# A change to a kernel

A Trainium2 kernel in raw Bass. Each change is traced through the code before it is run; then its result is given, and at the end why.

## The inputs

From the reference program:

~~~python
kernel_name = 'mk_flamingo_gated_d1_seqx_r4_4e4fe0'
~~~

The reference program's inputs, by name, type and shape:

~~~text
x: float32 [2, 1024, 256]
ctx_768: float32 [2, 64, 192]
g_xattn: float32 [1]
g_ffn: float32 [1]
L0_xattn_g_x: float32 [256]
L0_xattn_b_x: float32 [256]
L0_xattn_g_c: float32 [192]
L0_xattn_b_c: float32 [192]
L0_xattn_Wq: float32 [256, 1024]
L0_xattn_Wk: float32 [192, 1024]
L0_xattn_Wv: float32 [192, 1024]
L0_xattn_Wo: float32 [1024, 256]
L0_ffn_router_w: float32 [256, 8]
L0_ffn_router_b: float32 [8]
L0_ffn_w1: float32 [8, 256, 512]
L0_ffn_b1: float32 [8, 512]
L0_ffn_w2: float32 [8, 512, 256]
L0_ffn_b2: float32 [8, 256]
L0_ffn_sw1: float32 [2, 256, 512]
L0_ffn_sb1: float32 [2, 512]
L0_ffn_sw2: float32 [2, 512, 256]
L0_ffn_sb2: float32 [2, 256]
~~~

## The kernel

This version passes the check below. Parts that the changes do not touch are left out, as marked.

~~~python
import numpy as np
import concourse.bass as bass
from concourse import mybir
from contextlib import ExitStack
F32 = mybir.dt.float32
F32R = mybir.dt.float32r
I32 = mybir.dt.int32
U32 = mybir.dt.uint32
ALU = mybir.AluOpType
ACT = mybir.ActivationFunctionType
AX = mybir.AxisListType
P = 128
BATCH, SEQ, D = 2, 1024, 256
TOK = BATCH * SEQ
NT = TOK // P
TPB = SEQ // P
KD = D // P
# ... lines 18 to 21 left out
E, S, HID = 8, 2, 512
HC = HID // P
SHC = S * HC
TOPK = 2
SLOT_TILES = TOK * TOPK // P + E - 1
SLOTS = SLOT_TILES * P
SUB = 256
TPS = SUB // P
NSUB = TOK // SUB
EARLY = 6
PAIRS = SHC // 2
# ... lines 33 to 37 left out
GROUPS = ((0, 4), (4, 8), (8, NT))
LEAD = 4
ROW = D + 1
# ... lines 41 to 43 left out
def build(nc, x, ctx, g_xattn, g_ffn, g_x, b_x, g_c, b_c, Wq, Wk, Wv, Wo,
          router_w, router_b, w1, b1, w2, b2, sw1, sb1, sw2, sb2, out):
    st = ExitStack()
    with st:
# ... lines 48 to 54 left out
        y_tok = nc.dram_tensor("y_tok", [TOPK * TOK + SLOTS, D], F32, kind="Internal").ap()
        HT_WORDS, W_WORDS, SW_WORDS = SHC * SUB, E * HC * D, S * KD * HID
        AT_X = 0
        AT_COLS = AT_X + NT * D
        AT_Y = AT_COLS + 2 * KD * SUB
        AT_YT = AT_Y + NT * ROW
        AT_W = AT_YT + KD * TOK
        AT_SW = AT_W + 2 * W_WORDS
# ... lines 63 to 69 stand in the diff
        def at_words(name, shape, word, dt=F32):
            return nc.alloc_sbuf_tensor_at(name, shape, dt, offset=origin + 4 * word)
        def split(name, shape, hi_word, lo_word):
            return (at_words(name + "_hi", shape, hi_word, F32R), at_words(name + "_lo", shape, lo_word, F32R))
        xs_all = at_words("xs_all", [P, NT, D], AT_X)
        y_all = at_words("y_all", [P, NT, ROW], AT_Y)
        yT = at_words("yT", [P, NT, KD, P], AT_YT)
        A_WORDS = BATCH * KD * HJ
        A = split("A", [P, BATCH, KD, HJ], AT_W, AT_W + A_WORDS)
        VW = split("VW", [P, BATCH, NPAIR, D], AT_W + 2 * A_WORDS, AT_W + 3 * A_WORDS)
# ... lines 80 to 86 stand in the diff
        sw2_s = [v[:, SW_WORDS:].rearrange("p (m n) -> p m n", m=SHC) for v in sw_s]
        wk_sb = at_words("wk_sb", [P, KC, INNER], AT_Y)
        wv_sb = at_words("wv_sb", [P, KC, INNER], AT_Y + KC * INNER)
        wq_sb = at_words("wq_sb", [P, KD, INNER], AT_YT)
        wo_sb = at_words("wo_sb", [P, NPAIR, D], AT_YT + KD * INNER)
# ... lines 92 to 101 left out
        assert end <= AT_W + 4 * A_WORDS
        (Eb0, Eb1, half_sum, zbuf, xn_raw, xn_hi, xn_lo, pt_hi, pt_lo, ybuf, yTb, vbd), scratch = row_of(AT_STEP, [
            ("Eb0", [P, H, CTX], F32), ("Eb1", [P, H, CTX], F32), ("half_sum", [P, H, CTX // 2], F32),
            ("zbuf", [P, 2, D], F32), ("xn_raw", [P, 2, KD, P], F32), ("xn_hi", [P, 2, KD, P], F32R),
            ("xn_lo", [P, 2, KD, P], F32R), ("pt_hi", [P, NPAIR, P], F32R), ("pt_lo", [P, NPAIR, P], F32R),
            ("ybuf", [P, 2, D], F32), ("yTb", [P, 2, KD, P], F32), ("vbd", [P, NPAIR, BATCH, P], F32)])
        Eb = (Eb0, Eb1)
        NVEC, NCVEC = SHC + 2 * KD + E * HC, 2 * KC
        PADT, PADE = NT // 2, E // 2
        (zero_row, vec_rows, cvec_rows, b2_rows, st1, ones, before, iota_e_i, iota_tile_i, iota_slot_i, iota_e, iota_tile, iota_slot,
         oh, chosen, run_t0, run_t1, run_e0, run_e1, full_tile, tiles_e, start_e, tot, place, picked, pos_f, passed,
         emap_f, dif, ex, den), end = row_of(scratch, [
             ("zero_row", [P, ROW], F32), ("vec_rows", [NVEC, P], F32), ("cvec_rows", [NCVEC, CK], F32), ("b2_rows", [COPIES * GAP, D], F32),
             ("st1", [P, NT, 6], F32), ("ones", [P, P], F32),
             ("before", [P, P], F32),
             ("iota_e_i", [P, E], I32), ("iota_tile_i", [P, NT], I32), ("iota_slot_i", [P, SLOT_TILES], I32),
             ("iota_e", [P, E], F32), ("iota_tile", [P, NT], F32), ("iota_slot", [P, SLOT_TILES], F32),
             ("oh", [P, TOPK, NT, E], F32), ("chosen", [P, NT, E], F32),
# ... lines 120 to 132 left out
        early = shared_buffers("early", AT_COLS, AT_STEP)
        late = shared_buffers("late", AT_W + W_WORDS, AT_W + W_WORDS + 2 * KD * SUB)
# ... lines 135 to 167 left out
        emap = sb("emap", [P, SLOT_TILES], I32)
# ... lines 169 to 179 left out
        ld_sw, ld_w1, ld_w2 = (sem(n) for n in ("ld_sw", "ld_w1", "ld_w2"))
# ... lines 181 to 201 left out
        sw_hi_ready, sw_ready, w1_hi_ready, w1_ready, w2_hi_ready, w2_dve, w2_pool = (
            sem(n) for n in ("sw_hi_ready", "sw_ready", "w1_hi_ready", "w1_ready", "w2_hi_ready", "w2_dve", "w2_pool"))
        route, chosen_ready, count_psum, dif_ready, ex_ready, pos_ready, routed_all = (
            sem(n) for n in ("route", "chosen_ready", "count_psum", "dif_ready", "ex_ready", "pos_ready", "routed_all"))
        cols_hi, cols_ready, comb_ready, ct_psum, bias_hi, cur_ready, sh_psum, sh_raw, sh_hi, sh_lo, acc_psum, acc_free = (
            sem(n) for n in ("cols_hi", "cols_ready", "comb_ready", "ct_psum", "bias_hi", "cur_ready", "sh_psum", "sh_raw",
                             "sh_hi", "sh_lo", "acc_psum", "acc_free"))
        second_choice, scattered = sem("second_choice"), sem("scattered")
# ... lines 210 to 215 left out
        bias_psum, bias_added = sem("bias_psum"), sem("bias_added")
# ... lines 217 to 221 left out
        y_tok_tiles = y_tok[0:TOPK * TOK, :].rearrange("(k t p) d -> p k t d", k=TOPK, p=P)
        block = st.enter_context(nc.Block())
        def at(t):
            return bass.ds(t, 1)
        def peeled(t):
            return isinstance(t, int)
        STEPS = range(-LEAD, NT + 3)
        LOOP0, LOOP1 = LEAD, NT - LEAD
# ... lines 230 to 232 left out
        def attention(eng, step, before={}):
            for i in range(STEPS.start, LOOP0):
                if i in before:
                    before[i]()
                step(i, i % 2, lambda t: 0 <= t < NT, i)
            with eng.Fori(0, (LOOP1 - LOOP0) // 2) as j:
                for par in range(2):
                    step(LOOP0 + par + j * 2, par, lambda t: True, None)
            for i in range(LOOP1, STEPS.stop):
                if i in before:
# ... lines 243 to 273 stand in the diff
        def _(sp):
            sp.dma_start(ctx_sb[:, :], ctx.rearrange("b j c -> (b j) c")).then_inc(ld_ctx, 16)
            sp.dma_start(wk_sb[0:CK], Wk.rearrange("(k p) n -> p k n", p=CK)).then_inc(ld_k, 16)
# ... lines 277 to 296 left out
            sp.dma_start(x_slot_tiles.rearrange("s p d -> p s d"),
                         zero_row[:, :].unsqueeze(1).broadcast_to([P, SLOT_TILES, ROW])).then_inc(zero_filled, 16)
            sp.wait_ge(o_psum, NT)
            sp.dma_start(w1_raw[:, :, :, :], w1.rearrange("e (k p) n -> p e k n", p=P)).then_inc(ld_w1, 16)
# ... lines 301 to 303 left out
            sp.dma_start(w2_raw[:, :, :, :], w2.rearrange("e (m p) n -> p e m n", p=P)).then_inc(ld_w2, 16)
            sp.wait_ge(scattered, 16 * TOPK * NT)
            sp.wait_ge(sh_lo, EARLY * PAIRS)
# ... lines 307 to 316 left out
            sp.wait_ge(ye_psum, SLOT_TILES)
            sp.wait_ge(y_stored[0], 16 * ((SLOT_TILES + 1) // 2))
            sp.wait_ge(y_stored[1], 16 * (SLOT_TILES // 2))
# ... lines 320 to 323 left out
            with sp.Fori(0, NT // TPS) as t:
                sp.wait_ge(out_ready, t * TPS + TPS)
                tiles = bass.ds(t * TPS, TPS)
                sp.dma_start(out_rows[:, tiles, :], xs_all[:, tiles, :]).then_inc(out_stored, 16)
            sp.wait_ge(out_stored, 16 * NT // TPS)
        @block.gpsimd
        def _(pool):
# ... lines 331 to 346 left out
            nc.gpsimd.iota(iota_slot_i[:, :], [[1, SLOT_TILES]], base=0, channel_multiplier=0).then_inc(counters, 1)
            nc.gpsimd.iota(spare[:, :], [[P, SLOT_TILES]], base=TOPK * TOK, channel_multiplier=1).then_inc(counters, 1)
            nc.gpsimd.memset(comb_cur[:, :, :], 0.0).then_inc(counters, 1)
            nc.gpsimd.memset(zero_row[:, 0:D], 0.0).then_inc(zeros_ready, 1)
            nc.gpsimd.iota(zero_row[:, D:].bitcast(I32), [[1, 1]], base=TOPK * TOK + SLOTS, channel_multiplier=0
                           ).then_inc(zeros_ready, 1)
            def twice(group):
                first, end = GROUPS[group]
# ... lines 355 to 379 left out
            def step(i, par, has, fixed):
                q = 1 - par
                if has(i + 1):
                    pool.wait_ge(exp_ready, i + 2)
                    if fixed is None or i >= 0:
                        pool.wait_ge(sum_ready, i + 1)
                    nc.gpsimd.tensor_tensor(half_sum[:, :, :], Eb[q][:, :, 0:CTX // 2], Eb[q][:, :, CTX // 2:], ALU.add
                                            ).then_inc(half_ready, 1)
                if has(i - 1):
                    pool.wait_ge(mv2_ready, i)
                    nc.gpsimd.tensor_tensor(ve2[:, q:q + 1], mv2[:, q, 1:2], eps_col[:, :], ALU.add).then_inc(ve2_ready, 1)
                    pool.wait_ge(ve2_ready, i)
                    nc.gpsimd.tensor_tensor(r2[:, q:q + 1], ve2[:, q:q + 1], minus_half[:, 0:1], ALU.pow
                                            ).then_inc(r2_ready, 1)
                if has(i + 1):
                    pool.wait_ge(rcp_ready, i + 2)
                    for g in range(2):
                        heads = slice(g * H // 2, (g + 1) * H // 2)
                        nc.gpsimd.tensor_tensor(Eb[q][:, heads, :], Eb[q][:, heads, :],
                                                rinv[:, q, heads].unsqueeze(2).broadcast_to([P, H // 2, CTX]), ALU.mult
                                                ).then_inc(p_ready, 1)
                if has(i + 3):
                    pool.wait_ge(xn_hi_ready, i + 4)
                    nc.gpsimd.tensor_tensor(xn_lo[:, q, :, :], xn_raw[:, q, :, :], xn_hi[:, q, :, :].bitcast(F32),
                                            ALU.subtract).then_inc(xn_ready, 1)
                if fixed in SW_STEPS:
                    for n in SW_STEPS[fixed]:
                        piece = slice(n * SW_PIECE, (n + 1) * SW_PIECE)
                        pool.wait_ge(sw_hi_ready, n + 1)
                        nc.gpsimd.tensor_tensor(sw_s[1][:, piece], sw_raw[:, piece], sw_s[0][:, piece].bitcast(F32),
                                                ALU.subtract).then_inc(sw_ready, 1)
            (cols_h, cols_l), stage, (hT_h, hT_l) = early
            def columns_rest(c):
                pool.wait_ge(cols_hi, c + 1)
                nc.gpsimd.tensor_tensor(cols_l[:, :, :, :], yT[:, c * TPS:(c + 1) * TPS, :, :],
                                        cols_h[:, :, :, :].bitcast(F32), ALU.subtract).then_inc(cols_ready, 1)
            attention(pool, step, {-1: others, NT - 2: first_names, NT - 1: lambda: columns_rest(0)})
            for c in LATER:
                for j in range(PAIRS):
                    pool.wait_ge(sh_hi, c * PAIRS + j + 1)
                    pair = slice(2 * j, 2 * j + 2)
                    nc.gpsimd.tensor_tensor(hT_l[:, pair, :], stage[:, j % 2, :, :], hT_h[:, pair, :].bitcast(F32),
                                            ALU.subtract).then_inc(sh_lo, 1)
                columns_rest(c + 1)
# ... lines 424 to 426 left out
            for k in range(TOPK):
                if k:
                    pool.wait_ge(scattered, 16 * NT)
                    name_rows(k)
                pool.wait_ge(second_choice, k + 1)
# ... lines 432 to 439 stand in the diff
                pool.wait_ge(ye_ready, s + 1)
                nc.gpsimd.indirect_dma_start(y_tok, bass.IndirectOffsetOnAxis(ap=dest[:, s:s + 1], axis=0),
                                             ysl[:, s % 2, :], None).then_inc(y_stored[s % 2], 16)
        @block.scalar
        def _(act):
# ... lines 445 to 449 left out
            for v, n in ((sb1.rearrange("s (m p) -> (s m) p", p=P), SHC), (g_x.rearrange("(k p) -> k p", p=P), KD),
                         (b_x.rearrange("(k p) -> k p", p=P), KD), (b1.rearrange("e (m p) -> (e m) p", p=P), E * HC)):
# ... lines 452 to 455 left out
            nc.scalar.activation(cvec_col[:, :], bank[0][0:CK, 2 * P:2 * P + NCVEC], ACT.Copy).then_inc(cvec_ready, 1)
# ... lines 457 to 460 left out
            def blocks(dst, n, src, scale):
# ... lines 462 to 464 left out
                for a in range(2):
                    rows = slice(a * DH, (a + 1) * DH)
                    nc.scalar.activation(dst[rows, g * 4:(g + 1) * 4, :, a * CTX:(a + 1) * CTX], src[rows],
                                         ACT.Copy, scale=float(scale)).then_inc(kv_ready, 1)
# ... lines 469 to 472 left out
            nc.scalar.activation(vec_col[:, :], bank[7][:, 0:NVEC], ACT.Copy).then_inc(vec_ready, 1)
# ... lines 474 to 481 left out
            def values_out():
                for n in range(2):
                    blocks(vbd, 2 + n, bank[V_BANKS[n]], 1.0)
                for n, (b, c) in enumerate(VW_ORDER):
                    act.wait_ge(vw_psum, n + 1)
                    nc.scalar.activation(VW[0][:, b, c:c + 2, :],
                                         bank[VW_BANKS[n % len(VW_BANKS)]].rearrange("p (c n) -> p c n", c=2),
                                         ACT.Copy).then_inc(vw_hi, 1)
                act.wait_ge(ld_gate, 32)
                nc.scalar.activation(tg[:, :], gate[:, :], ACT.Tanh).then_inc(tg_ready, 1)
            def step(i, par, has, fixed):
# ... lines 493 to 504 left out
                if has(i + 3):
# ... lines 506 to 513 left out
                    nc.scalar.activation(xn_hi[:, q, :, :], xn_raw[:, q, :, :], ACT.Copy).then_inc(xn_hi_ready, 1)
# ... lines 515 to 520 left out
                if has(i - 1):
# ... lines 522 to 525 left out
                    nc.scalar.activation(yTb[:, q, :, :], src, ACT.Copy)
                    nc.scalar.activation(yT[:, at(i - 1), :, :].rearrange("p a k n -> p (a k) n"), src, ACT.Copy
                                         ).then_inc(yt_ready, 1)
                    nc.scalar.activation(y_all[:, at(i - 1), 0:D].rearrange("p a d -> p (a d)"), ybuf[:, q, :], ACT.Copy
                                         ).then_inc(y_kept, 1)
                if fixed in SW_STEPS:
                    act.wait_ge(ld_sw, 32)
                    for n in SW_STEPS[fixed]:
                        piece = slice(n * SW_PIECE, (n + 1) * SW_PIECE)
                        nc.scalar.activation(sw_s[0][:, piece], sw_raw[:, piece], ACT.Copy).then_inc(sw_hi_ready, 1)
            def columns(c, buffers):
                nc.scalar.activation(buffers[0][0][:, :, :, :], yT[:, bass.ds(c * TPS, TPS), :, :], ACT.Copy
                                     ).then_inc(cols_hi, 1)
            def shared(c, buffers, pairs=range(PAIRS)):
                _, stage, (hT_h, _) = buffers
                for j in pairs:
                    act.wait_ge(sh_psum, c * PAIRS + (j + 1))
                    if not (peeled(c) and c * PAIRS + j < 2):
                        act.wait_ge(sh_lo, c * PAIRS + (j - 1))
                    for u in range(2):
                        last = nc.scalar.activation(stage[:, j % 2, u, :], bank[2 + j][:, u * SUB:(u + 1) * SUB], ACT.Gelu,
                                                    bias=sb1_col[:, 2 * j + u:2 * j + u + 1])
                    last.then_inc(sh_raw, 1)
                    act.wait_ge(sh_raw, c * PAIRS + (j + 1))
                    nc.scalar.activation(hT_h[:, 2 * j:2 * j + 2, :], stage[:, j % 2, :, :], ACT.Copy).then_inc(sh_hi, 1)
            def first_columns():
                act.wait_ge(yt_ready, TPS)
                columns(0, early)
            attention(act, step, {-2: fold_out, -1: values_out, NT - 2: first_columns,
                                  NT: lambda: shared(0, early, HALVES[0]), NT + 1: lambda: shared(0, early, HALVES[1])})
            act.wait_ge(yt_ready, NT)
            columns(1, early)
            act.wait_ge(dif_ready, 1)
# ... lines 559 to 574 stand in the diff
                                     ).then_inc(xt_hi, 1)
            def output(s, par):
                act.wait_ge(ye_psum, s + 1)
# ... lines 578 to 584 stand in the diff
                    act.wait_ge(h_psum, SLOT_TILES)
                    columns(EARLY, late)
                if not peeled(s) or s >= 2:
                    output(s - 2, par)
                act.wait_ge(ht_psum, s + 1)
                act.wait_ge(b1_ready, s + 1)
                if not peeled(s) or s >= 1:
                    act.wait_ge(ht_lo, s)
                for m in range(HC):
                    last = nc.scalar.activation(hr[:, m, :], bank[4 + par][:, m * P:(m + 1) * P], ACT.Gelu,
                                                bias=b1_cur[:, par, m:m + 1])
# ... lines 596 to 608 stand in the diff
            shared(EARLY, late)
            for c in range(EARLY + 1, NSUB):
                columns(c, late)
                shared(c, late)
        @block.tensor
        def _(pe):
# ... lines 615 to 672 left out
            def step(i, par, has, fixed):
# ... lines 674 to 743 left out
            def hidden(c, buffers, pairs=range(PAIRS)):
                (cols_h, cols_l), _, _ = buffers
                pe.wait_ge(cols_ready, c + 1)
                for j in pairs:
                    if not peeled(c) or c >= 1:
                        pe.wait_ge(sh_raw, (c - 1) * PAIRS + (j + 1))
                    for u in range(2):
                        s, hc = (2 * j + u) // HC, (2 * j + u) % HC
                        n = 0
                        for w_part, x_part in ((sw1_s[0], cols_h), (sw1_s[1], cols_h), (sw1_s[0], cols_l)):
                            for k in range(KD):
                                last = nc.tensor.matmul(bank[2 + j][:, u * SUB:(u + 1) * SUB],
                                                        w_part[:, s, k, hc * P:(hc + 1) * P], x_part[:, :, k, :],
                                                        start=(n == 0), stop=(n == 3 * KD - 1))
                                n += 1
                    last.then_inc(sh_psum, 1)
            def bias_columns(c):
                pe.wait_ge(comb_ready, turn_of(c) + 1)
                for t in range(TPS):
                    last = nc.tensor.transpose(bank[0][0:COPIES * GAP, t * P:(t + 1) * P], comb_cur[:, t, :], ident[:, :])
                last.then_inc(ct_psum, 1)
            def bias_products(c, start, done):
                pe.wait_ge(cur_ready, turn_of(c) + 1)
                for t in range(TPS):
                    nc.tensor.matmul(bank[6 + t][:, 0:D], bias_w[:, t * P:(t + 1) * P], bias_rows[:, :], start=start, stop=True
                                     ).then_inc(done, 1)
            def project(c, buffers, with_bias=True):
                _, _, (hT_h, hT_l) = buffers
                def products(j, h_part, w_parts, start=False, stop=False):
                    for t in range(TPS):
                        for m in (2 * j, 2 * j + 1):
                            for w_part in w_parts:
                                last = nc.tensor.matmul(bank[6 + t][:, 0:D], h_part[:, m, t * P:(t + 1) * P], w_part[:, m, :],
                                                        start=start and m == 2 * j and w_part is w_parts[0],
                                                        stop=stop and m == 2 * j + 1)
                        if stop:
                            last.then_inc(acc_psum, 1)
                pe.wait_ge(acc_free, c * TPS + TPS)
                for j in range(PAIRS):
                    pe.wait_ge(sh_hi, c * PAIRS + (j + 1))
                    products(j, hT_h, sw2_s, start=(j == 0))
                    if j >= 1:
                        pe.wait_ge(sh_lo, c * PAIRS + j)
                        products(j - 1, hT_l, sw2_s[0:1])
                pe.wait_ge(sh_lo, c * PAIRS + PAIRS)
                products(PAIRS - 1, hT_l, sw2_s[0:1], stop=not with_bias)
                if with_bias:
                    bias_products(c, False, acc_psum)
            def hidden_first(half):
                pe.wait_ge(sw_ready, 8)
                hidden(0, early, HALVES[half])
            attention(pe, step, {-2: fold, -1: values, NT: lambda: hidden_first(0), NT + 1: lambda: hidden_first(1)})
            project(0, early, with_bias=False)
            pe.wait_ge(chosen_ready, 1)
            chosen_flat = chosen[:, :, :].rearrange("p t e -> p (t e)")
            nc.tensor.matmul(bank[0][:, 0:P], before[:, :], chosen_flat, start=True, stop=True)
# ... lines 800 to 819 stand in the diff
                    pe.wait_ge(xt_lo, s - 1)
# ... lines 821 to 828 stand in the diff
                n = 0
                for h_part, w_part in ((hr_hi, w2_s[0]), (hr_hi, w2_s[1]), (hr_lo, w2_s[0])):
                    for m in range(HC):
                        last = nc.tensor.matmul(bank[6 + par][:, 0:D], h_part[:, par, m, :],
                                                w_part[:, at(expert), m, :].rearrange("p e n -> p (e n)"),
# ... lines 834 to 841 stand in the diff
                n = 0
                for x_part, w_part in ((xsT_hi, w1_s[0]), (xsT_hi, w1_s[1]), (xsT_lo, w1_s[0])):
                    for k in range(KD):
                        last = nc.tensor.matmul(bank[2 + par][:, :], x_part[:, k, :],
                                                w_part[:, at(expert), k, :].rearrange("p e n -> p (e n)"),
                                                start=(n == 0), stop=(n == 3 * KD - 1))
                        n += 1
                last.then_inc(h_psum, 1)
                if not peeled(s) or s + 1 < SLOT_TILES:
# ... lines 851 to 859 stand in the diff
                for m in range(HC):
# ... lines 861 to 879 stand in the diff
            nc.vector.memset(b2_rows[:, :], 0.0).then_inc(rows_zeroed, 1)
            dve.wait_ge(ld_ctx, 16)
            nc.vector.bn_stats(stc[:, :], ctx_sb[:, :]).then_inc(cst_ready, 1)
# ... lines 883 to 885 left out
            nc.vector.tensor_scalar(cn[:, :], ctx_sb[:, :], mvc[:, 0:1], rc[:, 0:1], ALU.subtract, ALU.mult
                                    ).then_inc(cn_ready, 1)
            def statistics(first, end):
                for t in range(first, end):
# ... lines 890 to 892 left out
            def moments(first, end):
                for t in range(first, end):
# ... lines 895 to 903 left out
            def fold_rest():
                for n in range(8):
# ... lines 906 to 908 left out
                    part = [a[:, :, k, c * P:(c + 2) * P].rearrange("p b (c n) -> p c b n", c=2) for a in A]
                    nc.vector.tensor_tensor(part[1], bank[n % 4 + 1].rearrange("p (c b n) -> p c b n", c=2, b=BATCH),
                                            part[0].bitcast(F32), ALU.subtract).then_inc(fold_lo, 1)
                    statistics(GROUPS[1][0] + n, GROUPS[1][0] + n + 1)
                moments(*GROUPS[1])
            def values_rest():
                statistics(GROUPS[1][0] + 8, NT)
                moments(*GROUPS[2])
                for n, (b, c) in enumerate(VW_ORDER):
                    dve.wait_ge(vw_psum, n + 1)
                    dve.wait_ge(vw_hi, n + 1)
                    nc.vector.tensor_tensor(VW[1][:, b, c:c + 2, :],
                                            bank[VW_BANKS[n % len(VW_BANKS)]].rearrange("p (c n) -> p c n", c=2),
                                            VW[0][:, b, c:c + 2, :].bitcast(F32), ALU.subtract).then_inc(vw_lo, 1)
# ... lines 923 to 937 left out
            def step(i, par, has, fixed):
# ... lines 939 to 947 left out
                if has(i + 4):
# ... lines 949 to 953 left out
                    nc.vector.tensor_scalar(zbuf[:, par, :], xs_all[:, at(t), :].rearrange("p a d -> p (a d)"),
                                            mv1[:, at(t), 0:1].rearrange("p a d -> p (a d)"), r1[:, at(t)],
                                            ALU.subtract, ALU.mult).then_inc(z_ready, 1)
# ... lines 957 to 960 left out
                if has(i):
                    dve.wait_ge(pt_psum, i * 2 + 2)
                    dve.wait_ge(pt_hi_ready, i + 1)
                    nc.vector.tensor_tensor(pt_lo[:, :, :], psum[:, 6 * BANK:8 * BANK].rearrange("p (c n) -> p c n", c=NPAIR),
                                            pt_hi[:, :, :].bitcast(F32), ALU.subtract).then_inc(pt_lo_ready, 1)
# ... lines 966 to 992 left out
                if has(i + 2):
# ... lines 994 to 996 left out
                    nc.vector.tensor_tensor(Eb[par][:, :, :], scores, mx[:, par, :].unsqueeze(2).broadcast_to([P, H, CTX]),
                                            ALU.subtract).then_inc(sub_ready, 1)
# ... lines 999 to 1003 left out
            def columns_rest(c, buffers):
                cols_h, cols_l = buffers[0]
                dve.wait_ge(cols_hi, c + 1)
                nc.vector.tensor_tensor(cols_l[:, :, :, :], yT[:, bass.ds(c * TPS, TPS), :, :],
                                        cols_h[:, :, :, :].bitcast(F32), ALU.subtract).then_inc(cols_ready, 1)
            def hidden_rest(c, j, buffers):
                _, stage, (hT_h, hT_l) = buffers
                dve.wait_ge(sh_hi, c * PAIRS + (j + 1))
                pair = slice(2 * j, 2 * j + 2)
                nc.vector.tensor_tensor(hT_l[:, pair, :], stage[:, j % 2, :, :], hT_h[:, pair, :].bitcast(F32),
                                        ALU.subtract).then_inc(sh_lo, 1)
            def bias_weights(c):
                nc.vector.tensor_copy(
                    comb_cur[:, :, :].rearrange("p t (n e) -> p t n e", n=COPIES)[:, :, :, 0:BIAS_ROWS],
                    comb[:, bass.ds(c * TPS, TPS), :].unsqueeze(2).broadcast_to([P, TPS, COPIES, BIAS_ROWS])
                    ).then_inc(comb_ready, 1)
            def bias_split(c):
                dve.wait_ge(ct_psum, turn_of(c) + 1)
                nc.vector.tensor_copy(bias_w[:, :], bank[0][0:COPIES * GAP, 0:SUB]).then_inc(bias_hi, 1)
                dve.wait_ge(bias_hi, turn_of(c) + 1)
                r = slice(GAP, 2 * GAP)
                nc.vector.tensor_tensor(bias_w[r, :], bank[0][r, 0:SUB], bias_w[r, :].bitcast(F32), ALU.subtract
                                        ).then_inc(cur_ready, 1)
            def add_shared(c, t, done, there=acc_psum):
                dve.wait_ge(there, c * TPS + (t + 1))
                row = xs_all[:, at(c * TPS + t), :].rearrange("p a d -> p (a d)")
                nc.vector.scalar_tensor_tensor(row, bank[6 + t][:, 0:D], half_tg[:, 0:1], row, ALU.mult, ALU.add
                                               ).then_inc(done, 1)
# ... lines 1032 to 1038 left out
            nc.vector.tensor_tensor(dif[:, :], val[:, :, 1], val[:, :, 0], ALU.subtract).then_inc(dif_ready, 1)
# ... lines 1040 to 1067 left out
            link(nc.vector.tensor_tensor(start_e[:, :], ends, tiles_e[:, :], ALU.subtract))
            link(nc.vector.tensor_tensor(place[:, :, :], upto, tot[:, :, :], ALU.subtract))
# ... lines 1070 to 1077 left out
            link(nc.vector.tensor_tensor(passed[:, :, :], iota_slot[:, :].unsqueeze(2).broadcast_to([P, SLOT_TILES, E - 1]),
                                         ends[:, 0:E - 1].unsqueeze(1).broadcast_to([P, SLOT_TILES, E - 1]), ALU.is_ge))
            link(nc.vector.tensor_reduce(emap_f[:, :], passed[:, :, :], AX.X, ALU.add))
            link(nc.vector.tensor_copy(emap[:, :], emap_f[:, :]))
# ... lines 1082 to 1086 left out
            for k in range(TOPK):
                link(nc.vector.tensor_tensor(ohp[:, k, :, :], oh[:, k, :, :],
                                             prob[:, k, :].unsqueeze(2).broadcast_to([P, NT, E]), ALU.mult))
            link(nc.vector.memset(comb[:, :, :], 1.0))
            link(nc.vector.tensor_tensor(place[:, :, :], ohp[:, 0, :, :], ohp[:, 1, :, :], ALU.add))
            nc.vector.tensor_scalar(comb[:, :, 0:E], place[:, :, :], float(S), None, ALU.mult).then_inc(routed_all, 1)
# ... lines 1093 to 1118 stand in the diff
                nc.vector.tensor_tensor(xsT_lo[:, :, :], bank[par][:, 0:D].rearrange("p (k n) -> p k n", k=KD),
                                        xsT_hi[:, :, :].bitcast(F32), ALU.subtract).then_inc(xt_lo, 1)
            def hidden_left(s, par):
# ... lines 1122 to 1129 stand in the diff
                dve.wait_ge(h_psum, s + 1)
                nc.vector.tensor_copy(hs[:, :], bank[2 + par][:, :]).then_inc(h_ready, 1)
                if not peeled(s) or s + 1 < SLOT_TILES:
                    turned(s + 1, 1 - par)
                else:
# ... lines 1135 to 1150 stand in the diff
                    dve.wait_ge(y_loaded[t // GROUP_OUT], 16 * TOPK)
                dve.wait_ge(acc_free, min(t + 1, EARLY * TPS) + 2)
                row = xs_all[:, t, :]
                for k in range(TOPK):
                    if k:
                        dve.wait_ge(first_added, t + 1)
                    last = k == TOPK - 1 and t < LAST * TPS
# ... lines 1158 to 1161 left out
            for c in range(EARLY, NSUB):
                bias_weights(c)
                for j in range(PAIRS):
                    hidden_rest(c, j, late)
                    if j == 1:
                        bias_split(c)
# ... lines 1168 to 1170 left out
                if c < LAST:
                    columns_rest(c + 1, late)
                    for t in range(GROUP_OUT):
                        add_routed(t)
                else:
                    for t in range(GROUP_OUT + PAIRS * PER_PAIR, NT):
                        add_routed(t)
                    dve.wait_ge(both_added, TPS)
                for t in range(TPS):
                    add_shared(c, t, out_ready if c == LAST else acc_free)
# ... lines 1181 to 1198 left out
~~~

## The check

Each version is built for the chip and then run in the instruction-level simulator with its race detector on. The run must end, and the outputs must be finite and agree with the reference within bounds. A version can fail by a data race, a semaphore race, a deadlock, NaN or inf, wrong values, a read of memory that it has not written, or a refusal by the build. The simulator fills memory that was never written with NaN and refuses most reads of bytes that still belong to an earlier tile.

## Change 1, to the kernel above

~~~diff
--- before.py
+++ after.py
@@ -63,7 +63,8 @@
         AT_STEP = AT_SW + 4 * SW_WORDS
         AT_W2 = AT_STEP + 2 * SUB * 2 + 2 * HT_WORDS
         END = AT_W2 + W_WORDS
-        assert AT_COLS + W_WORDS <= AT_YT + EARLY * KD * SUB
+        AT_W2_HI = AT_YT + EARLY * KD * SUB - W_WORDS
+        assert AT_W2_HI >= AT_COLS
         ALIGN = 32
         origin = -(-nc.sbuf_base // ALIGN) * ALIGN
         sb("mapped", [P, END])
@@ -80,7 +81,7 @@
         w1_raw = at_words("w1_raw", [P, E, KD, HID], AT_W)
         w1_s = split("w1", [P, E, KD, HID], AT_W + W_WORDS, AT_W)
         w2_raw = at_words("w2_raw", [P, E, HC, D], AT_W2)
-        w2_s = split("w2", [P, E, HC, D], AT_COLS, AT_W2)
+        w2_s = split("w2", [P, E, HC, D], AT_W2_HI, AT_W2)
         sw_raw = at_words("sw_raw", [P, 2 * SW_WORDS], AT_SW + 2 * SW_WORDS)
         sw_s = split("sw", [P, 2 * SW_WORDS], AT_SW, AT_SW + 2 * SW_WORDS)
         sw1_s = [v[:, 0:SW_WORDS].rearrange("p (s k n) -> p s k n", s=S, k=KD) for v in sw_s]
@@ -243,31 +244,41 @@
                     before[i]()
                 step(i, i % 2, lambda t: 0 <= t < NT, i)
         SW_PIECE = 2 * SW_WORDS // 8
-        SW_STEPS = {-2: (0, 1), -1: (2, 3), 0: (4,), 1: (5,), 2: (6,), 3: (7,)}
-        SPLIT_W1 = 2
-        W1_PER = E // (EARLY - SPLIT_W1)
+        SW_STEPS = {-2: (0, 1, 2, 3), LOOP1: (4,), LOOP1 + 1: (5,), LOOP1 + 2: (6,), LOOP1 + 3: (7,)}
+        SPLIT = 2
+        W1_FIRST, W1_PER = 2, (E - 2) // (EARLY - 2 - SPLIT)
+        W2_EARLY = range(5, 7)
+        W2_SPLIT = (*W2_EARLY, 7, 1, 2, 3, 4, 0)
+        W2_POOL, W2_DVE = (1, 3), (7, 2, 4, 0)
         LATER = (0, 1)
         HALVES = (range(0, PAIRS // 2), range(PAIRS // 2, PAIRS))
         def turn_of(c):
-            return c - len(LATER) if not peeled(c) else EARLY - 1 - len(LATER) + c if c in LATER else c
-        def shared_early(eng, step, biases):
-            with eng.Fori(SPLIT_W1, EARLY - 1) as c:
-                step(c, early, more=True)
-            for c in LATER:
-                biases(c)
-            step(EARLY - 1, early, more=False)
+            if peeled(c) and c in LATER:
+                return EARLY - 1 - len(LATER) + c
+            return c if peeled(c) and c >= EARLY - 1 else c - len(LATER)
+        def shared_early(eng, step, last):
+            step(SPLIT, slice(0, W1_FIRST), None)
+            with eng.Fori(SPLIT + 1, EARLY - 1) as c:
+                n = c - (SPLIT + 1)
+                step(c, bass.ds(n * W1_PER + W1_FIRST, W1_PER), n)
+            last()
         ROUTED0 = 5
         ROUTED1 = SLOT_TILES - 2
         UNROLL = 4
         assert (ROUTED1 - ROUTED0) % UNROLL == 0
-        def routed(eng, step):
+        def routed(eng, step, back=None):
+            def expert(t):
+                return None if back is None or peeled(t) and t < 0 else eng.value_load(emap[0:1, at(t)], min_val=0,
+                                                                                      max_val=E - 1)
             for s in range(ROUTED0):
-                step(s, s % 2)
+                step(s, s % 2, expert(s), expert(s - (back or 0)))
             with eng.Fori(0, (ROUTED1 - ROUTED0) // UNROLL) as j:
+                first = j * UNROLL + ROUTED0
+                found = [expert(first + (u - (back or 0))) for u in range(UNROLL + (back or 0))]
                 for u in range(UNROLL):
-                    step(j * UNROLL + (u + ROUTED0), (u + ROUTED0) % 2)
+                    step(j * UNROLL + (u + ROUTED0), (u + ROUTED0) % 2, found[u + (back or 0)], found[u])
             for s in range(ROUTED1, SLOT_TILES):
-                step(s, s % 2)
+                step(s, s % 2, expert(s), expert(s - (back or 0)))
         def tiles_before(s, par):
             return (s // 2) * 16 if peeled(s) else (s - par) * 8
         @block.sync
@@ -432,8 +443,8 @@
                 for t in range(NT):
                     nc.gpsimd.indirect_dma_start(x_slot, bass.IndirectOffsetOnAxis(ap=pos[:, k, t:t + 1], axis=0),
                                                  y_all[:, t, :], None).then_inc(scattered, 16)
-            for e in range(1, E, 2):
-                pool.wait_ge(w2_hi_ready, e + 1)
+            for e in W2_POOL:
+                pool.wait_ge(w2_hi_ready, W2_SPLIT.index(e) + 1)
                 nc.gpsimd.tensor_tensor(w2_s[1][:, e, :, :], w2_raw[:, e, :, :], w2_s[0][:, e, :, :].bitcast(F32),
                                         ALU.subtract).then_inc(w2_pool, 1)
             for s in range(SLOT_TILES):
@@ -559,16 +570,28 @@
             nc.scalar.activation(ex[:, :], dif[:, :], ACT.Exp).then_inc(ex_ready, 1)
             shared(1, early)
             columns(2, early)
-            def shared_step(c, buffers, more):
-                shared(c, buffers)
-                if more:
-                    columns(c + 1, buffers)
+            def shared_step(c, experts1, n):
+                shared(c, early)
+                columns(c + 1, early)
                 act.wait_ge(ld_w1, 16)
-                part = bass.ds((c - SPLIT_W1) * W1_PER, W1_PER)
-                nc.scalar.activation(w1_s[0][:, part, :, :], w1_raw[:, part, :, :], ACT.Copy).then_inc(w1_hi_ready, 1)
-            shared_early(act, shared_step, lambda c: None)
+                nc.scalar.activation(w1_s[0][:, experts1, :, :], w1_raw[:, experts1, :, :], ACT.Copy
+                                     ).then_inc(w1_hi_ready, 1)
+                if n is not None:
+                    act.wait_ge(ld_w2, 16)
+                    act.wait_ge(cols_ready, c + 1)
+                    w2_round(at(n + W2_EARLY.start))
             def w2_round(e):
                 nc.scalar.activation(w2_s[0][:, e, :, :], w2_raw[:, e, :, :], ACT.Copy).then_inc(w2_hi_ready, 1)
+            def last_early():
+                shared(EARLY - 1, early, HALVES[0])
+                act.wait_ge(cols_ready, EARLY)
+                act.wait_ge(scattered, 16 * TOPK * NT)
+                for e in W2_SPLIT[2:4]:
+                    w2_round(at(e))
+                shared(EARLY - 1, early, HALVES[1])
+                for e in W2_SPLIT[4:]:
+                    w2_round(at(e))
+            shared_early(act, shared_step, last_early)
             def turned(s, par):
                 act.wait_ge(xt_psum, s + 1)
                 nc.scalar.activation(xsT_hi[:, :, :], bank[par][:, 0:D].rearrange("p (k n) -> p k n", k=KD), ACT.Copy
@@ -578,7 +601,7 @@
                 if not peeled(s) or s >= 2:
                     act.wait_ge(y_stored[par], tiles_before(s, par))
                 nc.scalar.activation(ysl[:, par, :], bank[6 + par][:, 0:D], ACT.Copy).then_inc(ye_ready, 1)
-            def step(s, par):
+            def step(s, par, *_):
                 if not peeled(s) or s + 1 < SLOT_TILES:
                     turned(s + 1, 1 - par)
                 else:
@@ -596,13 +619,7 @@
                 last.then_inc(ht_raw, 1)
                 act.wait_ge(ht_raw, s + 1)
                 nc.scalar.activation(hr_hi[:, par, :, :], hr[:, :, :], ACT.Copy).then_inc(ht_hi, 1)
-            act.wait_ge(ld_w2, 16)
-            act.wait_ge(scattered, 16 * TOPK * NT)
-            for e in range(E // 2):
-                w2_round(e)
             turned(0, 0)
-            for e in range(E // 2, E):
-                w2_round(e)
             routed(act, step)
             for s in (SLOT_TILES - 2, SLOT_TILES - 1):
                 output(s, s % 2)
@@ -800,20 +817,26 @@
             nc.tensor.matmul(bank[1][:, 0:P], ones[:, :], chosen_flat, start=True, stop=True).then_inc(count_psum, 1)
             hidden(1, early)
             project(1, early, with_bias=False)
-            def shared_step(c, buffers, more):
+            def shared_step(c, *_, buffers=early):
                 hidden(c, buffers, HALVES[0])
                 bias_columns(c)
                 hidden(c, buffers, HALVES[1])
                 project(c, buffers)
-            def late_biases(c):
-                pe.wait_ge(acc_free, EARLY * TPS)
-                if c:
-                    pe.wait_ge(bias_added, c * TPS)
+            def last_early():
+                c = EARLY - 1
+                bias_columns(LATER[0])
+                hidden(c, early, HALVES[0])
+                pe.wait_ge(acc_free, c * TPS + TPS)
+                bias_products(LATER[0], True, bias_psum)
+                bias_columns(LATER[1])
+                hidden(c, early, HALVES[1])
+                pe.wait_ge(bias_added, TPS)
+                bias_products(LATER[1], True, bias_psum)
                 bias_columns(c)
-                bias_products(c, True, bias_psum)
+                pe.wait_ge(bias_added, 2 * TPS)
+                project(c, early)
             pe.wait_ge(b2_ready, 1)
-            shared_early(pe, shared_step, late_biases)
-            pe.wait_ge(bias_added, len(LATER) * TPS)
+            shared_early(pe, shared_step, last_early)
             def turn(s, par):
                 pe.wait_ge(xsl_loaded[par], tiles_before(s, par) + 16)
                 if not peeled(s) or s >= 2:
@@ -821,8 +844,7 @@
                 for k in range(KD):
                     last = nc.tensor.transpose(bank[par][:, k * P:(k + 1) * P], xsl[:, par, k * P:(k + 1) * P], ident[:, :])
                 last.then_inc(xt_psum, 1)
-            def give(s, par):
-                expert = pe.value_load(emap[0:1, at(s)], min_val=0, max_val=E - 1)
+            def give(s, par, expert):
                 pe.wait_ge(ht_lo, s + 1)
                 if not peeled(s) or s >= 2:
                     pe.wait_ge(ye_ready, s - 1)
@@ -834,8 +856,7 @@
                                                 start=(n == 0), stop=(n == 3 * HC - 1))
                         n += 1
                 last.then_inc(ye_psum, 1)
-            def step(s, par):
-                expert = pe.value_load(emap[0:1, at(s)], min_val=0, max_val=E - 1)
+            def step(s, par, expert, expert_before):
                 pe.wait_ge(xt_lo, s + 1)
                 if not peeled(s) or s >= 2:
                     pe.wait_ge(h_ready, s - 1)
@@ -851,9 +872,9 @@
                     turn(s + 1, 1 - par)
                 if not peeled(s) or s >= 2:
                     if peeled(s) and s == 2:
-                        pe.wait_ge(w2_dve, E // 2)
-                        pe.wait_ge(w2_pool, E // 2)
-                    give(s - 2, par)
+                        pe.wait_ge(w2_dve, len(W2_EARLY) + len(W2_DVE))
+                        pe.wait_ge(w2_pool, len(W2_POOL))
+                    give(s - 2, par, expert_before)
                 pe.wait_ge(h_ready, s + 1)
                 if not peeled(s) or s >= 2:
                     pe.wait_ge(ht_raw, s - 1)
@@ -861,19 +882,21 @@
                     last = nc.tensor.transpose(bank[4 + par][:, m * P:(m + 1) * P], hs[:, m * P:(m + 1) * P], ident[:, :])
                 last.then_inc(ht_psum, 1)
             turn(0, 0)
-            pe.wait_ge(w1_ready, EARLY - SPLIT_W1)
+            pe.wait_ge(w1_ready, EARLY - 1 - SPLIT)
             pe.wait_ge(sh_raw, EARLY * PAIRS)
             pe.wait_ge(acc_free, EARLY * TPS + 2)
-            routed(pe, step)
-            give(SLOT_TILES - 2, (SLOT_TILES - 2) % 2)
+            routed(pe, step, back=2)
+            def last_give(s):
+                give(s, s % 2, pe.value_load(emap[0:1, at(s)], min_val=0, max_val=E - 1))
+            last_give(SLOT_TILES - 2)
             hidden(EARLY, late, range(0, 1))
-            give(SLOT_TILES - 1, (SLOT_TILES - 1) % 2)
+            last_give(SLOT_TILES - 1)
             hidden(EARLY, late, range(1, PAIRS))
             bias_columns(EARLY)
             pe.wait_ge(ye_ready, SLOT_TILES)
             project(EARLY, late)
             for c in range(EARLY + 1, NSUB):
-                shared_step(c, late, False)
+                shared_step(c, buffers=late)
         @block.vector
         def _(dve):
             dve.sem_inc(acc_free, 2)
@@ -1093,26 +1116,46 @@
             dve.wait_ge(routed_all, 1)
             for t in range(TPS):
                 add_shared(1, t, acc_free)
-            def shared_step(c, buffers, more):
+            def w2_rest(e):
+                nc.vector.tensor_tensor(w2_s[1][:, e, :, :], w2_raw[:, e, :, :], w2_s[0][:, e, :, :].bitcast(F32),
+                                        ALU.subtract).then_inc(w2_dve, 1)
+            def shared_step(c, experts1, n):
                 bias_weights(c)
                 for j in range(PAIRS):
-                    hidden_rest(c, j, buffers)
+                    hidden_rest(c, j, early)
                     if j == 1:
                         bias_split(c)
-                if more:
-                    columns_rest(c + 1, buffers)
-                dve.wait_ge(w1_hi_ready, c - (SPLIT_W1 - 1))
-                part = bass.ds((c - SPLIT_W1) * W1_PER, W1_PER)
-                nc.vector.tensor_tensor(w1_s[1][:, part, :, :], w1_raw[:, part, :, :],
-                                        w1_s[0][:, part, :, :].bitcast(F32), ALU.subtract).then_inc(w1_ready, 1)
+                columns_rest(c + 1, early)
+                dve.wait_ge(w1_hi_ready, 1 if n is None else n + 2)
+                nc.vector.tensor_tensor(w1_s[1][:, experts1, :, :], w1_raw[:, experts1, :, :],
+                                        w1_s[0][:, experts1, :, :].bitcast(F32), ALU.subtract).then_inc(w1_ready, 1)
                 for t in range(TPS):
                     add_shared(c, t, acc_free)
-            def late_biases(c):
+                if n is not None:
+                    dve.wait_ge(w2_hi_ready, n + 1)
+                    w2_rest(at(n + W2_EARLY.start))
+            def last_early():
+                c = EARLY - 1
+                bias_weights(LATER[0])
+                bias_split(LATER[0])
+                bias_weights(LATER[1])
+                for j in HALVES[0]:
+                    hidden_rest(c, j, early)
+                for t in range(TPS):
+                    add_shared(LATER[0], t, bias_added, bias_psum)
+                bias_split(LATER[1])
                 bias_weights(c)
+                for j in HALVES[1]:
+                    hidden_rest(c, j, early)
+                for t in range(TPS):
+                    add_shared(LATER[1], t, bias_added, bias_psum)
                 bias_split(c)
+                for e in W2_DVE[:-1]:
+                    dve.wait_ge(w2_hi_ready, W2_SPLIT.index(e) + 1)
+                    w2_rest(at(e))
                 for t in range(TPS):
-                    add_shared(c, t, bias_added, bias_psum)
-            shared_early(dve, shared_step, late_biases)
+                    add_shared(c, t, acc_free)
+            shared_early(dve, shared_step, last_early)
             def turned(s, par):
                 dve.wait_ge(xt_hi, s + 1)
                 nc.vector.tensor_tensor(dest[:, at(s)], xsl[:, par, D:].bitcast(I32), spare[:, at(s)], ALU.min)
@@ -1122,8 +1165,7 @@
                 dve.wait_ge(ht_hi, s + 1)
                 nc.vector.tensor_tensor(hr_lo[:, par, :, :], hr[:, :, :], hr_hi[:, par, :, :].bitcast(F32), ALU.subtract
                                         ).then_inc(ht_lo, 1)
-            def step(s, par):
-                expert = dve.value_load(emap[0:1, at(s)], min_val=0, max_val=E - 1)
+            def step(s, par, expert, _):
                 if not peeled(s) or s >= 2:
                     dve.wait_ge(ht_raw, s - 1)
                 nc.vector.tensor_copy(b1_cur[:, par, :], b1_col[:, bass.ds(expert * HC, HC)]).then_inc(b1_ready, 1)
@@ -1135,16 +1177,11 @@
                     columns_rest(EARLY, late)
                 if not peeled(s) or s >= 1:
                     hidden_left(s - 1, 1 - par)
-            def w2_rest(e):
-                dve.wait_ge(w2_hi_ready, e + 1)
-                nc.vector.tensor_tensor(w2_s[1][:, e, :, :], w2_raw[:, e, :, :], w2_s[0][:, e, :, :].bitcast(F32),
-                                        ALU.subtract).then_inc(w2_dve, 1)
-            for e in range(0, E // 2, 2):
-                w2_rest(e)
             turned(0, 0)
-            for e in range(E // 2, E, 2):
-                w2_rest(e)
-            routed(dve, step)
+            for e in W2_DVE[-1:]:
+                dve.wait_ge(w2_hi_ready, W2_SPLIT.index(e) + 1)
+                w2_rest(at(e))
+            routed(dve, step, back=0)
             hidden_left(SLOT_TILES - 1, (SLOT_TILES - 1) % 2)
             def add_routed(t):
                 if t % GROUP_OUT == 0:
~~~

### Trace

1. Hunks in order.
- Layout: `w2_s` high half moves from AT_COLS to `AT_W2_HI`.
- `SW_STEPS` rescheduled; new W1/W2 split tables; `turn_of`, `shared_early` and `routed` rewritten (`emap` loads hoisted).
- Pool: w2 low halves for experts 1, 3 (`w2_hi_ready`, `w2_pool`).
- ACT: w1 split at c=2,3,4, w2 high halves inside the loop and in `last_early`; the old block of w2 rounds removed.
- PE: `last_early` interleaves `bias_columns`, `hidden`, `bias_products` (banks 0, 2-5, 6, 7); expert passed as an argument; thresholds on `w2_dve`, `w2_pool`, `w1_ready`.
- DVE: matching `last_early`, `w2_rest`, w1 low halves.

2. Words: AT_COLS=4096, AT_Y=5120, AT_YT=5120+16*257=9232, AT_W=13328, AT_SW=29712, AT_STEP=37904, AT_W2=43024. `AT_W2_HI` = 9232+3072-8192 = 4112, at least 4096; byte 16448 is a multiple of 32. END is unchanged. Expert e occupies 4112+1024e: e0 4112-5136 (cols plus 16 words of `y_all`), e1 to e4 end exactly at 9232 (`y_all`), e5 9232-10256 (yT chunks 0, 1), e6 chunks 2, 3, e7 11280-12304 (chunks 4, 5). Chunks 6 and 7 start at 12304 and survive.

3. Can e5 overwrite yT still being read? ACT writes it at c=3, n=0, after `act.wait_ge(cols_ready, c + 1)` = 4. Pool does `columns_rest` 0, 1, 2 and DVE 3, 4, 5, so 4 means chunks 0 to 3 are consumed. At c=4 the wait is 5 and e6 needs chunks 2, 3. e7 comes after `cols_ready` 6. ACT's own `columns` reads of those chunks are covered by the same wait, since Pool and DVE wait `cols_hi` before they increment `cols_ready`. Each margin is at least what is needed. Scatter reads only `y_all`, below 9232, so e5 and e6 need no `scattered` wait.

4. Do e1 and e0 hit live data? `W2_SPLIT[2:4]` = (7, 1) follows `scattered` 64*8 = 512, all 32 scatters. e0 is last, after `shared(5, HALVES[1])`, whose j=3 wait is `sh_psum` 24: PE has then read `cols_h` and `cols_l` for the last time. DVE's write of `cols_l` is covered by `cols_ready` 6.

5. Who fills `w2_raw` before the first read? `act.wait_ge(ld_w2, 16)` now stands at c=3. Might SP's load wait on something later than that? The lines just before that load are left out; the load stands before SP's `scattered` wait, and the DVE routing chain ends before its c=2 step. Nothing printed makes a cycle. Early stage and hT end at 37904+1024+4096 = 43024, so they do not touch `w2_raw`.

6. w1: c=2 takes 0:2, then n=0 takes 2:5 and n=1 takes 5:8, since W1_PER = 6//2 = 3. `w1_hi_ready` reaches 1, 2, 3; DVE waits 1, n+2 = 2, 3; PE waits `w1_ready` 3. Complete coverage.

7. w2 counts. ACT order 5,6,7,1,2,3,4,0. DVE waits 1, 2 for e5, e6; 3 for e7; 5 for e2; 7 for e4; 8 for e0. Pool waits 4 for e1 and 6 for e3. `w2_dve` totals 6 and `w2_pool` 2, matching PE's `2 + 4` and `2`. Each expert's low half has one writer.

8. Shared-weight pieces: steps -2 and 12 to 15, all with `fixed` set, in the order 0..7 on both ACT and Pool. PE needs `sw_ready` 8 before step 16. Pieces 2, 3 now precede `values_out`; destination 30736-31760 lies past the A/VW area, whose asserted end is AT_W+4*A_WORDS. No printed buffer lives there at that time.

9. `turn_of`: 2, 3, 4 give 0, 1, 2; LATER 0, 1 give 3, 4; 5, 6, 7 stay. DVE issues `bias_weights` in order 2,3,4,0,1,5,6,7, and PE `bias_columns` in the same order. `comb_ready`, `ct_psum`, `bias_hi` and `cur_ready` thresholds run 1..8 without a gap.

10. Does the new interleaving deadlock? DVE: weights(0), split(0) needs `ct_psum` 4; PE's first act is `bias_columns(0)`, needing `comb_ready` 4. PE hidden H0 needs `cols_ready` 6 and `sh_raw` 17, 18. It waits `acc_free` 12: initial 2 plus ten adds for c=0..4, reached. `bias_products(0)` needs `cur_ready` 4, `bias_columns(1)` needs 5, issued by DVE before its `hidden_rest`. ACT H0 runs on `sh_psum` 21, 22, then waits `scattered`, which Pool reaches with no dependence on c=5. PE H1 is issued before the `bias_added` 2 wait; DVE adds chunk 0 after `hidden_rest` 0, 1, available from ACT H0. Split(1) uses `ct_psum` 5; weights(5) gives 6; `hidden_rest` 2, 3 use ACT H1; adds for chunk 1 use `bias_psum` 3, 4; split(5) uses `ct_psum` 6. DVE then waits w2 high up to 7, which ACT issues after H1 with no further wait. It closes.

11. Reuse within that interleaving. `bias_w` rewritten by split(0): DVE has waited `acc_psum` 10, after `bias_products(4)`. By split(1): `bias_psum` 2 seen. By split(5): `bias_psum` 4 seen. `comb_cur` is rewritten only after the matching `ct_psum`. Bank 0 is retransposed only after `comb_ready`, incremented behind the split that read it on DVE. Banks 6 and 7: `acc_free` 12, then `bias_added` 2, then 4 before `project(5)`. Each group restarts with `start`, no other group being open in those banks, so the PSUM page of the Trainium skill on `first_mm` clearing a bank is respected.

12. hT and xs rows. PE hidden(5) follows project(4), and ACT rewrites `hT_h` after `sh_psum` 21. Row read-after-write on DVE, which the VectorE page of the Trainium skill says needs a semaphore: chunk 0's earlier add is behind `acc_free` 12 and then `bias_psum`. The later routed adds come after DVE's `acc_psum` 11, itself after PE's `bias_added` 4.

13. `routed`: for PE back=2, s=0, 1 pass None for the earlier expert and `give` is skipped. Loop trip 0: first=5, found = experts 3..8, step 5 gets found[2]=5 and found[0]=3. Trip 7: first=33, last step 36 gets 36 and 34. Tail 37, 38 give 35, 36; `last_give` does 37, 38. Back=0 on DVE gives found[u] twice, harmless. ACT gets None into `*_`. More values are live at once (six on PE), while total PE loads are 8+6+4+2 = 20 against 11+9+2 = 22. The register limit is not given.

14. Startup of routing: PE waits `sh_raw` 24 (banks 2-5 drained) and `acc_free` 14. `turn(0,0)` writes bank 0 after project waited `cur_ready` 6. DVE's e0 sits after `turned(0,0)`, whose `xt_hi` follows ACT's eighth round.

15. No fault is found. The riskiest access is e5/e6 over yT while the early chunks still run, closed by `act.wait_ge(cols_ready, c + 1)`; the residue is the unseen SP lines before the w2 load and register pressure. The forecast is a pass.

Verdict before the run: it passes the check (chance of passing: 84 in 100).

### Result

The version passed the check.

## Why change 1 passed

A near version failed with a data race:

~~~text
RaceCondition: Single-core race (core 0)
WRITE(w2_hi_60) without proper synchronization with prior op READ(y_all_50) that updates scattered to 256, but this WRITE only waited on scattered >= 0. The prior op is SDMA packets on SWDGE queue 0 (qPoolDynamic) engines 0,1,2,3,4,5,6,7,8,9,10,11,12,13,14,15 (#15 on engine 0).
Prior Instruction I-531 :  PL DMACopy out=[dt.float32@x_slot_set:[[257, 4992], [1, 257]]] in=[dt.float32@y_all_50_set+3855:[[4112, 128], [1, 257]], dt.int32@pos_set+15:[[32, 128], [1, 1]], R[Pool_last_index_529]] queue=qPoolDynamic mode=Copy oob_is_err=True cce_op=AluOpType.bypass single_packet=False ant_dge_precooked=False  update:S[scattered]+=16
[cut]
~~~

From that version to this one:

~~~diff
--- before.py
+++ after.py
@@ -64,5 +64,6 @@
         AT_W2 = AT_STEP + 2 * SUB * 2 + 2 * HT_WORDS
         END = AT_W2 + W_WORDS
-        assert AT_COLS + W_WORDS <= AT_YT + EARLY * KD * SUB
+        AT_W2_HI = AT_YT + EARLY * KD * SUB - W_WORDS
+        assert AT_W2_HI >= AT_COLS
         ALIGN = 32
         origin = -(-nc.sbuf_base // ALIGN) * ALIGN
@@ -81,5 +82,5 @@
         w1_s = split("w1", [P, E, KD, HID], AT_W + W_WORDS, AT_W)
         w2_raw = at_words("w2_raw", [P, E, HC, D], AT_W2)
-        w2_s = split("w2", [P, E, HC, D], AT_COLS, AT_W2)
+        w2_s = split("w2", [P, E, HC, D], AT_W2_HI, AT_W2)
         sw_raw = at_words("sw_raw", [P, 2 * SW_WORDS], AT_SW + 2 * SW_WORDS)
         sw_s = split("sw", [P, 2 * SW_WORDS], AT_SW, AT_SW + 2 * SW_WORDS)
~~~

The riskiest change is writing w2's high half inside the c loop, before `act.wait_ge(scattered, 16 * TOPK * NT)` in `last_early`. Round n=0 writes expert 5 while Pool's scatters may still be reading `y_all`, which holds words 5120 to 9232.

The closing line is `AT_W2_HI = AT_YT + EARLY * KD * SUB - W_WORDS`: 9232 + 3072 - 8192 = 4112. Expert 5 then starts at 4112 + 5 * 1024 = 9232, exactly where `y_all` ends. Experts 5 and 6 touch only yT chunks 0 to 3, which `act.wait_ge(cols_ready, c + 1)` covers.

The near version kept base `AT_COLS`, 4096. There expert 5 covers 9216 to 10240, so its first 16 words are the last 16 of `y_all` tile 15. The message fits: the read is at `y_all_50_set+3855` = 15 * 257, its update brings `scattered` to 256, the sixteenth scatter of the first pass, and the write of `w2_hi_60` waited on `scattered >= 0`. It prints no expert for the write, but only experts 5 and 6 are written before the `scattered` wait, and expert 6 starts at 10240, past `y_all`, so it is expert 5.

In the kernel before change 1 the same base was safe because the `scattered` wait stood before every w2 round. The rule comes from the message: a write over bytes an outstanding DMA reads must be synchronized with it, here by a wait on `scattered`. The DMA page agrees that the full count means completion.

On a chip. No chip run of this version is shown, and a pass in the simulator leaves that open.

The trace in hindsight. The forecast was right. Steps 2 and 3 decided it: the base of 4112 puts experts 1 to 4 wholly below 9232 and expert 5 at 9232, and step 3 concludes that e5 and e6 "need no `scattered` wait". Step 15 names yT as the riskiest access; the near run failed instead at the `y_all` edge, already closed in those steps. Recounted: `scattered` 512, `acc_free` 12 and 14, `turn_of` 0 to 7, W1_PER 3, PE loads 20 against 22. Step 5 rested on left-out SP lines and step 8 on an unprinted HJ; step 10's claim about Pool also passes left-out lines. The pass settles, for the simulator and the build, the doubts about the SP load order and register pressure.

To carry over. When a write into an aliased SBUF region is moved ahead of a wait, recount each slice's first and last word against every neighbouring buffer that the wait protected. An overlap of 16 words with a buffer that a DMA still reads is enough for a race.
